# Per-group PSUM accumulation in the tensor engine's `sums_of`: matmul order, start and stop flags, and output rows of the count matmuls

A Trainium2 kernel in raw Bass, reviewed for correctness before it was run.

## The reference

~~~python
import numpy as np
import jax
import jax.numpy as jnp
def _softmax(x, axis=-1):
    return jax.nn.softmax(x, axis=axis)
def _gelu(x):
    return jax.nn.gelu(x, approximate=True)
def _silu(x):
    return jax.nn.silu(x)
def _sigmoid(x):
    return jax.nn.sigmoid(x)
def _layernorm(x, axis=-1, eps=1e-05):
    m = jnp.mean(x, axis=axis, keepdims=True)
    v = jnp.var(x, axis=axis, keepdims=True)
    return (x - m) / jnp.sqrt(v + eps)
def _scatter_add(tgt, idx, src, axis=0):
    return tgt.at[idx].add(src)
def _segment_sum(src, seg, n):
    return jax.ops.segment_sum(src, seg, n)
kernel_name = 'mk_gnn_preln_d1_gnn_r8_cac31f'
def setup_inputs(seed: int=0):
    np.random.seed(seed)
    _w = jnp.asarray
    def _rec_inputs():
        import jax
        import jax.numpy as jnp
        _gk = jax.random.key(seed)
        x = -0.0003713 + 1 * jax.random.normal(jax.random.fold_in(_gk, 1), (6250, 128), jnp.float32)
        _s = jax.random.randint(jax.random.fold_in(_gk, 2), (50000,), 0, 6250, jnp.int32)
        _d = jax.random.randint(jax.random.fold_in(_gk, 3), (50000,), 0, 6250, jnp.int32)
        _loop = jnp.arange(6250, dtype=jnp.int32)
        src = jnp.concatenate([_s, _d, _loop])
        dst = jnp.concatenate([_d, _s, _loop])
        _o = jnp.argsort(dst, stable=True)
        src = src[_o]
        dst = dst[_o]
        edge_type_8 = jax.random.randint(jax.random.fold_in(_gk, 12), (106250,), 0, 8, jnp.int32)
        return (x, src, dst, edge_type_8)
    x, src, dst, edge_type_8 = _rec_inputs()
    def _L0_gnn_setup():
        import jax, jax.numpy as jnp
        import numpy as np
        N_NODES = 12500
        N_EDGES = 75000
        DIM = 128
        NUM_RELS = 8
        key = jax.random.key(seed)
        k_x, k_ei, k_et, k_w, k_root = jax.random.split(key, 5)
        x = jax.random.normal(k_x, (N_NODES, DIM), dtype=jnp.float32)
        edge_index = jax.random.randint(k_ei, (2, N_EDGES), 0, N_NODES, dtype=jnp.int64)
        edge_type = jax.random.randint(k_et, (N_EDGES,), 0, NUM_RELS, dtype=jnp.int64)
        W = jax.random.normal(k_w, (NUM_RELS, DIM, DIM), dtype=jnp.float32) * 0.05
        W_root = jax.random.normal(k_root, (DIM, DIM), dtype=jnp.float32) * 0.05
        bias = jnp.zeros((DIM,), dtype=jnp.float32)
        return {'x': x, 'W': W, 'W_root': W_root, 'bias': bias, 'edge_index': edge_index, 'edge_type': edge_type}
    _L0_gnn_all = _L0_gnn_setup()
    _L0_gnn_in = {k: v for k, v in _L0_gnn_all.items() if k in ('W', 'W_root', 'bias')}
    del _L0_gnn_all
    return {'x': x, 'src': src, 'dst': dst, 'edge_type_8': edge_type_8, 'L0_gnn_W': _L0_gnn_in['W'], 'L0_gnn_W_root': _L0_gnn_in['W_root'], 'L0_gnn_bias': _L0_gnn_in['bias']}
def reference(x, src, dst, edge_type_8, L0_gnn_W, L0_gnn_W_root, L0_gnn_bias):
    import jax
    import jax.numpy as jnp
    def _L0_gnn_ref(x, W, W_root, bias, edge_index, edge_type):
        import jax, jax.numpy as jnp
        import numpy as np
        N_NODES = 12500
        N_EDGES = 75000
        DIM = 128
        NUM_RELS = 8
        src = edge_index[0]
        dst = edge_index[1]
        n = x.shape[0]
        num_rels = W.shape[0]
        x_j = x[src]
        out = x @ W_root + bias
        for r in range(num_rels):
            m = (edge_type == r).astype(x.dtype)
            msg = x_j @ W[r] * m[:, None]
            agg = jax.ops.segment_sum(msg, dst, num_segments=n)
            cnt = jax.ops.segment_sum(m, dst, num_segments=n)
            out = out + agg / jnp.maximum(cnt, 1.0)[:, None]
        return out
    edge_index = jnp.stack([src, dst])
    h = jnp.maximum(_layernorm(x, axis=-1), 0.0)
    x = x + _L0_gnn_ref(h, L0_gnn_W, L0_gnn_W_root, L0_gnn_bias, edge_index, edge_type_8)
    return x
_drawn_inputs = setup_inputs
def setup_inputs(seed=0):
    import zlib
    import numpy as np
    out = dict(_drawn_inputs(seed))
    spreads = {'L0_gnn_bias': (0.0, 0.1)}
    factors = {}
    for name, (base, spread) in spreads.items():
        noise = np.random.default_rng([zlib.crc32(name.encode()), seed]).standard_normal(out[name].shape)
        drawn = base * np.exp(spread * noise) if base else spread * noise
        out[name] = jnp.asarray(drawn.astype(out[name].dtype))
    for name, factor in factors.items():
        out[name] = (out[name] * factor).astype(out[name].dtype)
    return out
~~~

## The kernel before

This version passed the check below.

Parts that the change does not touch are left out, as marked.

~~~python
from contextlib import ExitStack
from math import ceil, floor, sqrt
import numpy as np
import concourse.bass as bass
from concourse import mybir
P = 128
F = 128
R = 8
N = 6250
E = 106250
WHOLE = 48
SPARE = 5
RAW = P + SPARE
TILES = WHOLE + ceil((E - WHOLE * P) / RAW)
GT = 3
GROUPS = 5
IT = GT * GROUPS
BLK = 116
ITERS = ceil(TILES / IT)
BLOCKS = ceil(N / BLK)
LAG = 2
GALL = ceil(TILES / GT)
ENDG = (ITERS - 1) * GROUPS
TAILB = range(BLOCKS - LAG - 2, BLOCKS)
ENDB = TAILB[0]
ENDI = ITERS - 2
EARLY = ENDI * GROUPS
LASTN = N - (BLOCKS - 1) * BLK
LC = N // P
REST = N - P * LC
REST_CUTS = (0, REST // 16 * 16, REST)
NORM_CUTS = [0, 4] + list(range(10, 47, 6)) + [LC + 1]
NORM_STEPS = len(NORM_CUTS) - 1
LOADS = 6
CH = BLOCKS // LOADS
BLK_CUTS = (0, BLK // 16 * 16, BLK)
RING = 5
LIVE = 4
SEG = BLK * R
RC = 126
RG = RC // GT
CHUNKS = ceil(TILES / RC)
ROWS_L = TILES - (CHUNKS - 1) * RC
PAD_DST = N
PAD_TYPE = 31
EPS = 1e-5
NODES_PER_TILE = N * RAW / E
FLAT = 6.0
PLACES = 8
# ... lines 50 to 55 left out
EDGES_L = E - start_of(TILES - 1)
WINDOWS = [window(j) for j in range(GT)]
WINN = WINDOWS[-1][1]
WIN = WINN * R
OHW = max(b - a for a, b in WINDOWS) * R
SPAN = RING * BLK
TRASH = ceil(BLOCKS * SEG / P) * P
INV_STEPS = 3
ADDS = R + 1
VW = F + 4
XG = 8
AHEAD = LAG + 3
FIRST = 2 * GROUPS
DEEP = FIRST
ZERO_CUTS = (0, 200, LIVE * BLK, SPAN + WINN)
H_STORES = 16 * (NORM_STEPS + len(REST_CUTS) - 1)
NODE_BITS = 13
NOWHERE = 1023
HOLE = float(NOWHERE << NODE_BITS)
LOOPS = 16
SLOTS = 32
ABOVE = 4096.0
LOOP_FLAG = 1024.0
PARTS = ((0, 1), (1, 2), (3, 2), (5, 2))
PART_GROUPS = [c0 * RG for c0, n in PARTS]
PART_FROM = 3
PART_ITERS = 4
STATICS = PART_FROM + PART_ITERS * (len(PARTS) - 1) + 2
CHECKS = 4 * len(PARTS) + 5
RAW_TILES = ceil(E / P)
RAW_LAST = E - (RAW_TILES - 1) * P
assert WINN == 32 and BLOCKS == ITERS and GALL * GT == TILES and GALL == ENDG + 2 and CH * LOADS == BLOCKS
assert XG * GT > IT and XG <= 2 * GROUPS and N < 1 << NODE_BITS and WHOLE >= XG * GT and RC % GT == 0 and ROWS_L % GT == 0
def rgcn(nc, x, src, dst, etype, w, w_root, bias, out):
    f32, bf16, i32 = mybir.dt.float32, mybir.dt.bfloat16, mybir.dt.int32
    ALU, ACT, AX = mybir.AluOpType, mybir.ActivationFunctionType, mybir.AxisListType
    table = nc.dram_tensor("h_table", [N, F], f32, kind="Internal").ap()
    sums = nc.dram_tensor("segment_sums", [TRASH + P, VW], f32, kind="Internal").ap()
    with ExitStack() as ctx:
        def sb(name, shape, dt=f32):
            return ctx.enter_context(nc.sbuf_tensor(name, shape, dt))
        def pb(name, shape, dt=f32):
            return ctx.enter_context(nc.psum_tensor(name, shape, dt))
        def sem(name):
            return ctx.enter_context(nc.semaphore(name))
# ... lines 101 to 143 left out
        onehot = sb("onehot", [P, IT, OHW])
        loophot = sb("loophot", [GT * SLOTS, GROUPS, WIN], bf16)
        loop_far = sb("loop_far", [GT * SLOTS, WIN])
        ring = sb("ring", [P, 2, R, SPAN + WINN])
# ... lines 148 to 163 left out
        ones = sb("ones", [P, P])
        ones_bf = sb("ones_bf", [P, P], bf16)
        flags_bf = sb("flags_bf", [GT * SLOTS, P], bf16)
        iota = sb("iota", [P, WIN])
        zeros = sb("zeros", [P, SEG])
# ... lines 169 to 200 left out
        g_c = sb("g_c", [P, R])
        acc = pb("acc", [P, GROUPS, 2, 256])
        fin = pb("fin", [P, 2, 512])
        zp = pb("zp", [P, 512])
# ... lines 205 to 230 left out
        top_full, loops_T, loop_key_ready = sem("top_full"), sem("loops_T"), sem("loop_key_ready")
        onehot_ready, loop_far_ready, loophot_ready = sem("onehot_ready"), sem("loop_far_ready"), sem("loophot_ready")
        gathered = [sem(f"gathered{j}") for j in range(2 * IT)]
        group_summed, group_added = sem("group_summed"), sem("group_added")
        passed = sem("passed")
        fold_done, summed, slot_clear = sem("fold_done"), sem("summed"), sem("slot_clear")
# ... lines 237 to 276 left out
        def run_iterations(eng, iteration, end, before_loop=lambda: None):
# ... lines 278 to 282 left out
            end()
        acc_flat = acc[:, :, :, :].rearrange("p q a w -> p (q a w)")
        leadT = acc_flat[0:RC, 1024:1024 + CHUNKS]
        baseT = acc_flat[:, 2048:2048 + CHUNKS * RG]
# ... lines 287 to 297 left out
        def _(sp):
            def rows_of(v, t, rows, chunks, w, step=RAW):
                ap = [[step, rows], [1, w]] if chunks is None else [[step, rows], [RC * step, chunks], [1, w]]
                return bass.AP(v.tensor, start_of(t), ap)
            def chunks(a, v):
                w, done = RAW + (a == 1), edges_in[a]
# ... lines 304 to 339 left out
            for step, (dest, rows, done) in enumerate(((h_all, table, h_blocks_in), (x_all, x, x_blocks_in))):
                for c in range(LOADS):
                    full = CH - (c == LOADS - 1)
                    sp.wait_ge(group_summed, step * LOADS + c + 1)
                    blocks = rows[c * CH * BLK:(c * CH + full) * BLK, :].rearrange("(b n) f -> n b f", n=BLK)
                    for a, e in zip(BLK_CUTS[:-1], BLK_CUTS[1:]):
# ... lines 346 to 387 left out
        def _(pool):
# ... lines 389 to 397 left out
            nc.gpsimd.iota(iota[:, :], [[1, WIN]], base=0, channel_multiplier=0,
                           allow_small_or_imprecise_dtypes=True).then_inc(iota_made, 1)
            nc.gpsimd.iota(laps_at[:, :], [[1, 1]], base=SPAN, channel_multiplier=SPAN,
                           allow_small_or_imprecise_dtypes=True).then_inc(laps_made, 1)
            nc.gpsimd.iota(row_at[:, :], [[RC, CHUNKS]], base=0, channel_multiplier=1,
                           allow_small_or_imprecise_dtypes=True).then_inc(rows_made, 1)
            nc.gpsimd.iota(low[:, :], [[BLK, ITERS], [0, GROUPS]], base=-BLK, channel_multiplier=0,
                           allow_small_or_imprecise_dtypes=True).then_inc(low_made, 1)
            nc.gpsimd.memset(zeros[:, :], 0.0).then_inc(zeros_made, 1)
            nc.gpsimd.memset(ones[:, :], 1.0).then_inc(ones_made, 1)
            nc.gpsimd.memset(ones_bf[:, :], 1.0).then_inc(ones_made, 1)
            nc.gpsimd.memset(flags_bf[:, :], LOOP_FLAG).then_inc(ones_made, 1)
            pool.wait_ge(src0_i, 1)
            for t in range(TILES):
                g = t // GT
                if t % GT == 0:
# ... lines 414 to 419 left out
                    if user_before(g) >= 0:
                        pool.wait_ge(group_summed, user_before(g) + 1)
                nc.gpsimd.indirect_dma_start(
                    out=hg[:, slot_of(t), :], out_offset=None, in_=x if g < XG else table,
# ... lines 424 to 426 left out
            with pool.If(general):
# ... lines 428 to 431 left out
                nc.gpsimd.iota(g_row[:, :], [[1, 1]], base=TRASH, channel_multiplier=1,
                               allow_small_or_imprecise_dtypes=True).then_inc(g_const, 1)
                pool.wait_ge(g_zeroed, 16)
                with pool.Fori(0, RAW_TILES) as t:
# ... lines 436 to 446 left out
        def _(act):
# ... lines 448 to 501 left out
            def loop_onehot(g, q, wait_for=None):
# ... lines 503 to 507 left out
                elif not isinstance(g, int) or g >= GROUPS:
                    act.wait_ge(group_summed, g - GROUPS + 1)
                if not static(g):
                    act.wait_ge(loophot_ready, g)
                nc.scalar.activation(loop_far[:, :], iota[0:GT * SLOTS, :], ACT.Abs,
                                     bias=loop_key[:, bass.ds(g, 1)], scale=-1.0).then_inc(loop_far_ready, 1)
                act.wait_ge(loop_far_ready, g + 1)
                nc.scalar.activation(loophot[:, q, :], loop_far[:, :], ACT.Relu,
                                     bias=ones[0:GT * SLOTS, 0:1], scale=-1.0).then_inc(loophot_ready, 1)
            def own_to_sbuf(b):
                if not static(b):
# ... lines 519 to 600 left out
        def _(dve):
# ... lines 602 to 818 left out
            def places_of(i, q0=0, q1=GROUPS):
                at = [dve.alloc_register(f"at{i if isinstance(i, int) else 'loop'}_{q}") for q in range(q0, q1)]
                dve.load(at, at_i[0:1, bass.ds(i, 1), q0:q1].rearrange("p a q -> p (a q)"))
                return q0 * [None] + [dve.snap(reg, donate=True, min_val=0, max_val=SPAN - 1) for reg in at]
            def onehots(i, q, n, between):
                g = i * GROUPS + q
# ... lines 825 to 835 left out
            def add_group(g, q, place, cleared_slots=None):
# ... lines 837 to 839 left out
                if not static(g):
                    dve.wait_ge(group_added, g)
                dve.wait_ge(group_summed, g + 1)
                nc.vector.tensor_tensor(ring[:, :, :, at], ring[:, :, :, at],
                                        acc[:, q, :, :].rearrange("p a (r n) -> p a r n", r=R),
                                        ALU.add).then_inc(group_added, 1)
            def finish_sums(b, groups):
# ... lines 847 to 1018 left out
            PLACE_LIMITS = ((dev[:, :], ALU.max, LIVE * BLK - WINN + 0.5), (dev[:, :], ALU.min, -0.5),
# ... lines 1020 to 1034 left out
                checks_done()
                nc.vector.tensor_reduce(bad1[:, :], bad[:, :], AX.X, ALU.max).then_inc(bad_ready, 1)
            def add_tail_roots():
                x_tail = x_all[0:BLK, TAILB[0]:, :].rearrange("p b f -> p (b f)")
                dve.wait_ge(tail_root, 1)
                nc.vector.tensor_tensor(x_tail, tail_roots, x_tail, ALU.add).then_inc(tail_root_added, 1)
            def parts_ready():
                dve.wait_ge(key_ready, len(PARTS))
                dve.wait_ge(loop_key_ready, len(PARTS))
            def in_turn(steps):
                for step in steps:
                    step()
            def make_last_block(b):
                slot = slice((b % RING) * BLK, (b % RING) * BLK + BLK)
                h_b = tail_hT[:, b - ENDB, :].unsqueeze(1).to_broadcast([P, R // 2, BLK])
                dve.wait_ge(summed, b + 1)
                dve.wait_ge(y_ready, b)
                if b == ENDB:
                    dve.wait_ge(tail_hT_ready, 1)
                for half, z_done in ((0, z_low), (1, z_high)):
                    rs = slice(half * (R // 2), (half + 1) * (R // 2))
                    dve.wait_ge(blk_made, 2 * b + half)
                    nc.vector.scalar_tensor_tensor(out=tail_own, in0=ring[:, 1, rs, slot], scalar=LOOP_FLAG / 2, in1=h_b,
                                                   op0=ALU.is_ge, op1=ALU.mult).then_inc(own_part_made, 1)
                    dve.wait_ge(z_done, b)
                    dve.wait_ge(own_part_made, 2 * b + half + 1)
                    nc.vector.tensor_tensor(blk[:, rs, :], ring[:, 0, rs, slot], tail_own, ALU.add).then_inc(blk_made, 1)
            def last_inverses(k, b, n):
                at = slice(b - ENDB, b - ENDB + n)
                dve.wait_ge(tail_cnt_T, k + 1)
                nc.vector.tensor_scalar(tail_unflag[:, at, :], tail_cntT[k], LOOP_FLAG / 2, 1.0 - LOOP_FLAG, ALU.is_ge,
                                        ALU.mult).then_inc(tail_inv_step, 1)
                dve.wait_ge(tail_inv_step, INV_STEPS * k + 1)
                nc.vector.scalar_tensor_tensor(out=tail_cnt1[:, at, :], in0=tail_cntT[k], scalar=1.0, in1=tail_unflag[:, at, :],
                                               op0=ALU.max, op1=ALU.add).then_inc(tail_inv_step, 1)
                dve.wait_ge(tail_inv_step, INV_STEPS * k + 2)
                nc.vector.reciprocal(tail_inv[:, at, :], tail_cnt1[:, at, :]).then_inc(tail_inv_step, 1)
                dve.wait_ge(tail_inv_step, INV_STEPS * (k + 1))
            def add_last_terms(b):
                x_b = x_all[0:BLK, b, :]
                dve.wait_ge(z_low, b + 1)
                if b == ENDB:
                    dve.wait_ge(tail_root_added, 1)
                for r in range(R):
                    z = fin[0:BLK, r // (R // 2), (r % (R // 2)) * F:(r % (R // 2) + 1) * F]
                    by = tail_inv[:, b - ENDB, r:r + 1]
                    if r == R // 2:
                        dve.wait_ge(z_high, b + 1)
                    if r == 0:
                        dve.wait_ge(y_ready, b)
                        nc.vector.tensor_scalar(even[:, :], z, by, None, ALU.mult).then_inc(term_added, 1)
                    else:
                        to = x_b if r % 2 else even[:, :]
                        if r > 1:
                            dve.wait_ge(term_added, terms_before(b) + r - 1)
                        nc.vector.scalar_tensor_tensor(out=to, in0=z, scalar=by, in1=to,
                                                       op0=ALU.mult, op1=ALU.add).then_inc(term_added, 1)
                dve.wait_ge(term_added, terms_before(b + 1))
                nc.vector.tensor_tensor(x_b, even[:, :], x_b, ALU.add).then_inc(y_ready, 1)
            def end():
                b0, b1, b2, b3 = TAILB
                at, at_last = places_of(ENDI), places_of(ITERS - 1, 0, GALL + 2 - (ITERS - 1) * GROUPS)
                onehots(ENDI, 0, GT, inverse_counts(b0 - 1))
                add_group(EARLY - 2, 3, at[0])
                onehots(ENDI, 1, GT, add_terms(b0 - 1, range(0, 3)))
                add_group(EARLY - 1, 4, at[1])
                finish_sums(b0, EARLY)
                finish_sums(b1, EARLY)
                in_turn(add_terms(b0 - 1, range(3, ADDS)))
                make_last_block(b0)
                add_group(EARLY, 0, at[2], 2 * b0)
                onehots(ENDI, 2, GT, [])
                last_inverses(0, b0, 2)
                add_last_terms(b0)
                onehots(ENDI, 3, GT, [])
                make_last_block(b1)
                add_group(EARLY + 1, 1, at[3])
                add_last_terms(b1)
                onehots(ENDI, 4, GT, [])
                add_group(EARLY + 2, 2, at[4])
                for q in range(2):
                    onehots(ITERS - 1, q, GT, [])
                add_group(EARLY + 3, 3, at_last[0])
                dve.wait_ge(bad_sum, 1)
                nc.vector.tensor_scalar(flag[:, :], badT, 1.0, None, ALU.min).then_inc(flag_ready, 1)
                add_group(EARLY + 4, 4, at_last[1])
                finish_sums(b2, ENDG)
                make_last_block(b2)
                add_group(ENDG, 0, at_last[2])
                last_inverses(1, b2, 1)
                add_last_terms(b2)
                add_group(ENDG + 1, 1, at_last[3])
                finish_sums(b3, GALL)
                make_last_block(b3)
                last_inverses(2, b3, 1)
                add_last_terms(b3)
            run_iterations(dve, iteration, end, parts_ready)
            dve.wait_ge(flag_ready, 1)
            general = dve.value_load(flag[0:1, 0:1], min_val=0, max_val=1)
            with dve.If(general):
                def chained(ins, k):
                    ins.then_inc(g_step, 1)
                    dve.wait_ge(g_step, k)
                    settled(dve)
                chained(nc.vector.memset(g_h[:, F:VW], 0.0), 1)
                chained(nc.vector.memset(g_h[:, F:F + 1], 1.0), 2)
                dve.wait_ge(g_const, 3)
                TILE_STEPS = 6
                def edge_tile(t):
                    s0 = 2 + t * TILE_STEPS
                    if not static(t):
                        dve.wait_ge(g_added, 16 * t)
                        settled(dve)
                    if isinstance(t, int) and t == RAW_TILES - 1:
                        nc.vector.memset(g_src[:, :], 0).then_inc(g_padded, 1)
                        nc.vector.memset(g_dst[:, :], -1).then_inc(g_padded, 1)
                        nc.vector.memset(g_typ[:, :], 0).then_inc(g_padded, 1)
                    dve.wait_ge(g_edges, 48 * (t + 1))
                    settled(dve)
                    nc.vector.tensor_copy(g_idx[:, :], g_src[:, :]).then_inc(g_idx_ready, 1)
                    chained(nc.vector.scalar_tensor_tensor(out=g_seg[:, :], in0=g_dst[:, :], scalar=float(R), in1=g_typ[:, :],
                                                           op0=ALU.mult, op1=ALU.add), s0 + 1)
                    key = g_seg[:, 0:1]
                    nc.vector.tensor_scalar(g_key[:, :], ones[:, :], key, None, ALU.mult).then_inc(g_keys, 1)
                    dve.wait_ge(g_spread, t + 1)
                    nc.vector.tensor_scalar(g_eq[:, :], fin[:, 0, 0:P], key, None, ALU.is_equal).then_inc(g_eq_ready, 1)
                    dve.wait_ge(g_eq_ready, t + 1)
                    chained(nc.vector.tensor_tensor(g_before[:, :], g_eq[:, :], g_low[:, :], ALU.mult), s0 + 2)
                    chained(nc.vector.tensor_reduce(g_col[:, 0:1], g_before[:, :], AX.X, ALU.add), s0 + 3)
                    chained(nc.vector.tensor_scalar(g_col[:, 0:1], g_col[:, 0:1], 0.5, None, ALU.is_lt), s0 + 4)
                    chained(nc.vector.scalar_tensor_tensor(out=g_col[:, 1:2], in0=key, scalar=-0.5, in1=g_col[:, 0:1],
                                                           op0=ALU.is_gt, op1=ALU.mult), s0 + 5)
                    chained(nc.vector.tensor_tensor(g_col[:, 2:3], key, g_row[:, :], ALU.subtract), s0 + 6)
                    nc.vector.scalar_tensor_tensor(out=g_put[:, :], in0=g_col[:, 1:2], scalar=g_col[:, 2:3],
                                                   in1=g_row[:, :], op0=ALU.mult, op1=ALU.add).then_inc(g_put_written, 1)
                    dve.wait_ge(g_put_written, t + 1)
                    dve.wait_ge(g_summed, t + 1)
                    settled(dve)
                    nc.vector.tensor_copy(g_v[:, :], fin[:, 1, 0:VW]).then_inc(g_put_ready, 1)
                edge_tile(0)
                with dve.Fori(1, RAW_TILES - 1) as t:
                    edge_tile(t)
                edge_tile(RAW_TILES - 1)
                def block_means(b, n, first_step):
                    dve.wait_ge(g_in, 16 * (b + 1))
                    dve.wait_ge(g_sums_in, 16 * (b + 1))
                    settled(dve)
                    chained(nc.vector.tensor_scalar(g_c[0:n, :], g_s[0:n, :, F], 1.0, None, ALU.max), first_step + 1)
                    chained(nc.vector.reciprocal(g_c[0:n, :], g_c[0:n, :]), first_step + 2)
                    for r in range(R):
                        last = nc.vector.tensor_scalar(g_s[0:n, r, 0:F], g_s[0:n, r, 0:F], g_c[0:n, r:r + 1], None, ALU.mult)
                    last.then_inc(g_means, 1)
                    dve.wait_ge(g_z, b + 1)
                    settled(dve)
                    nc.vector.tensor_tensor(g_out[0:n, :], zp[0:n, 0:F], g_x[0:n, :], ALU.add).then_inc(g_y, 1)
                steps_before = 2 + RAW_TILES * TILE_STEPS
                with dve.Fori(0, BLOCKS - 1) as b:
                    block_means(b, BLK, steps_before + 2 * b)
                block_means(BLOCKS - 1, LASTN, steps_before + 2 * (BLOCKS - 1))
        @block.tensor
        def _(pe):
            pe.wait_ge(ident_made, 2)
            pe.wait_ge(src0_f, 1)
            nc.tensor.transpose(src0T, src0_rows[:, :], ident[0:WHOLE, 0:WHOLE]).then_inc(src0_T, 1)
            pe.wait_ge(heads_ready, 2)
            pe.wait_ge(ones_made, 3)
            nc.tensor.matmul(leadT, lead[:, :, :].rearrange("p g j -> p (g j)"), e_rows[:, 1, :, 0],
                             start=True, stop=True).then_inc(base_T, 1)
            nc.tensor.matmul(baseT, ones[0:RC, :], heads[:, :, :].rearrange("p c g -> p (c g)"),
                             start=True, stop=True).then_inc(base_T, 1)
            def word_transposes(part):
                c0, n = PARTS[part]
                pe.wait_ge(words_full, part + 1)
                for k in range(n):
                    last = nc.tensor.transpose(wordsT[:, k * RC:(k + 1) * RC], words[:, k, 0:P], ident[0:RC, 0:RC])
                last.then_inc(words_T, 1)
            def loop_transposes(part):
                c0, n = PARTS[part]
                pe.wait_ge(top_full, part + 1)
                pe.wait_ge(words_sb, part + 1)
                for k in range(n):
                    for j in range(GT):
                        last = nc.tensor.matmul(loopsT[j * SLOTS:(j + 1) * SLOTS, k * RG:(k + 1) * RG],
                                                top[:, c0 + k, :], heads_of[:, :, j], start=True, stop=True,
                                                tile_position=(0, j * SLOTS))
                last.then_inc(loops_T, 1)
            word_transposes(0)
            loop_transposes(0)
            pe.wait_ge(src0_i, 1)
            pe.wait_ge(base_ready, 1)
            pe.wait_ge(minus_base_ready, 1)
            pe.wait_ge(loop_key_ready, 1)
            def count_laps():
                pe.wait_ge(laps_ready, 1)
                nc.tensor.matmul(lapsT, ones[:, 0:1], laps[:, :], start=True, stop=True).then_inc(laps_T, 1)
            def sums_of(i, q, n):
                g = i * GROUPS + q
                if not static(i):
                    pe.wait_ge(group_added, g - GROUPS + 1)
                both = acc[:, q, :, :].rearrange("p a (r n) -> p a r n", r=R)
                for j in range(n):
                    t = q * GT + j
                    a, e = WINDOWS[j]
                    hot = onehot[:, t, 0:(e - a) * R]
                    pe.wait_ge(onehot_ready, i * IT + t + 1)
                    slot = slot_of(i * IT + t)
                    if from_x(i, q):
                        pe.wait_ge(t_h_ready, i * IT + t + 1)
                    else:
                        pe.wait_ge(gathered[slot], 16 * uses_to(i * IT + t))
                    nc.tensor.matmul(both[:, 0, :, a:e], hg[:, slot, :], hot.rearrange("p (r n) -> p r n", r=R),
                                     start=(j == 0), stop=(j == n - 1), skip_group_check=True)
                    halves = hot.bitcast(bf16).rearrange("p (r n h) -> p r n h", r=R, h=2)[:, :, :, 1]
                    nc.tensor.matmul(both[:, 1, :, a:e], ones_bf[:, :], halves,
                                     start=False, stop=False, skip_group_check=True)
                pe.wait_ge(loophot_ready, g + 1)
                nc.tensor.matmul(acc[:, q, 1, :], flags_bf[:, :], loophot[:, q, :],
                                 start=False, stop=True, skip_group_check=True).then_inc(group_summed, 1)
            def own_transpose(b):
                if static(b):
                    pe.wait_ge(h_blocks_in, 16 * (LOADS * (len(BLK_CUTS) - 1) + 1))
                if not static(b):
                    pe.wait_ge(term_added, terms_before(b - 1) + 1)
                nc.tensor.transpose(ownT, h_all[0:BLK, b, :], ident[0:BLK, 0:BLK]).then_inc(own_T, 1)
            def count_transposes(b):
                at = (b % RING) * BLK
                pe.wait_ge(summed, b + 1)
                pe.wait_ge(own_sb, b + 1)
                for r in range(R):
                    last = nc.tensor.transpose(cntT[:, r:r + 1], ring[0:1, 1, r, at:at + BLK], ident[0:1, 0:1])
                last.then_inc(cnt_T, 1)
            def relations(b, r0, r1, done):
                if r0 == 0 and done is None:
                    pe.wait_ge(blk_made, 2 * b + 2)
                if not static(b) and r0 == R // 2:
                    pe.wait_ge(y_ready, b)
                for r in range(r0, r1):
                    at = (r % (R // 2)) * F
                    last = nc.tensor.matmul(fin[0:BLK, r // (R // 2), at:at + F], blk[:, r, :], w_sb[:, r, :],
                                            start=True, stop=True)
                if done is not None:
                    last.then_inc(done, 1)
            def root(n, first_one):
                nc.tensor.matmul(zp[0:n, 0:F], hT[:, 0:n], wr_sb[:, :], start=first_one, stop=False)
                return nc.tensor.matmul(zp[0:n, 0:F], ones[0:1, 0:n], bias_sb[:, :], start=False, stop=True)
            def root_of(b):
                pe.wait_ge(cnt_sb, b + 1)
                root(BLK, True).then_inc(z_root, 1)
            def iteration(i):
                b, done = block_of(i, LAG), block_of(i, LAG + 1)
                for q in range(GROUPS):
                    n = tiles_in(i, q)
                    if part_at(i, q, 3, 3) is not None:
                        pe.wait_ge(words_sb, part_at(i, q, 3, 3) + 1)
                    if part_at(i, q, 4, 0) is not None:
                        pe.wait_ge(loop_key_ready, part_at(i, q, 4, 0) + 1)
                    if static(i, STATICS - 2) and q == 3:
                        pe.wait_ge(tail_hT_ready, 1)
                    if static(i, STATICS - 1) and q == 3:
                        pe.wait_ge(tail_root_added, 1)
                    if n:
                        sums_of(i, q, n)
                    if static(i) and q == 0:
                        count_laps()
                    if static(i, 2) and q == 0:
                        pe.wait_ge(at_ready, 1)
                        pe.wait_ge(consts_in, 48)
                    if q == 0 and done is not None:
                        relations(done, R // 2 - 1, R // 2, z_low)
                        root_of(done)
                    if q == 1 and done is not None:
                        relations(done, R // 2, R, z_high)
                    if b is not None:
                        if q == 2:
                            own_transpose(b)
                        if q == 3:
                            count_transposes(b)
                        if q == 4:
                            relations(b, 0, R // 2 - 1, None)
                    if static(i, STATICS - 2) and q == 1:
                        tail_transposes()
                    if static(i, STATICS - 1) and q == 1:
                        tail_products()
                    if part_at(i, q, 3, 1) is not None:
                        pe.wait_ge(group_added, i * GROUPS + q - 2)
                        word_transposes(part_at(i, q, 3, 1))
                    if part_at(i, q, 3, 3) is not None:
                        pe.wait_ge(group_added, i * GROUPS + q - 2)
                        loop_transposes(part_at(i, q, 3, 3))
            def check_sum():
                pe.wait_ge(loop_key_ready, len(PARTS))
            def tail_transposes():
                pe.wait_ge(group_added, (STATICS - 2) * GROUPS - 1)
                for k, b in enumerate(TAILB):
                    last = nc.tensor.transpose(tailT[:, k * BLK:(k + 1) * BLK], h_all[0:BLK, b, :], ident[0:BLK, 0:BLK])
                last.then_inc(tail_T, 1)
            def tail_products():
                pe.wait_ge(group_added, (STATICS - 1) * GROUPS - 1)
                for k, b in enumerate(TAILB):
                    to = tail_roots[:, k * F:(k + 1) * F]
                    nc.tensor.matmul(to, tail_hT[:, k, :], wr_sb[:, :], start=True, stop=False)
                    last = nc.tensor.matmul(to, ones[0:1, 0:BLK], bias_sb[:, :], start=False, stop=True)
                last.then_inc(tail_root, 1)
            def tail_counts(k, b, n):
                pe.wait_ge(summed, b + n)
                for j in range(n):
                    at = ((b + j) % RING) * BLK
                    for r in range(R):
                        last = nc.tensor.transpose(tail_cntT[k][:, j, r:r + 1], ring[0:1, 1, r, at:at + BLK], ident[0:1, 0:1])
                last.then_inc(tail_cnt_T, 1)
            def last_relations(b):
                pe.wait_ge(blk_made, 2 * b + 1)
                pe.wait_ge(y_ready, b)
                relations(b, 0, R // 2, z_low)
                pe.wait_ge(blk_made, 2 * b + 2)
                relations(b, R // 2, R, z_high)
            def end():
                b0, b1, b2, b3 = TAILB
                relations(b0 - 1, R // 2 - 1, R // 2, z_low)
                root_of(b0 - 1)
                relations(b0 - 1, R // 2, R, z_high)
                sums_of(ENDI, 0, GT)
                tail_counts(0, b0, 2)
                last_relations(b0)
                sums_of(ENDI, 1, GT)
                sums_of(ENDI, 2, GT)
                last_relations(b1)
                sums_of(ENDI, 3, GT)
                pe.wait_ge(tail_inv_step, 2)
                sums_of(ENDI, 4, GT)
                pe.wait_ge(bad_ready, 1)
                pe.wait_ge(group_added, EARLY + 3)
                nc.tensor.matmul(badT, bad1[:, :], ones[:, 0:1], start=True, stop=True).then_inc(bad_sum, 1)
                sums_of(ITERS - 1, 0, GT)
                tail_counts(1, b2, 1)
                last_relations(b2)
                sums_of(ITERS - 1, 1, GT)
                tail_counts(2, b3, 1)
                last_relations(b3)
            run_iterations(pe, iteration, end, check_sum)
            pe.wait_ge(flag_ready, 1)
            general = pe.value_load(flag[0:1, 0:1], min_val=0, max_val=1)
            with pe.If(general):
                with pe.Fori(0, RAW_TILES) as t:
                    pe.wait_ge(g_keys, t + 1)
                    nc.tensor.matmul(fin[:, 0, 0:P], g_key[:, :], ident[:, :], start=True, stop=True).then_inc(g_spread, 1)
                    pe.wait_ge(g_eq_ready, t + 1)
                    pe.wait_ge(g_gathered, 16 * (t + 1))
                    nc.tensor.matmul(fin[:, 1, 0:VW], g_eq[:, :], g_h[:, :], start=True, stop=True).then_inc(g_summed, 1)
                def block_out(b, n):
                    pe.wait_ge(g_own, b + 1)
                    nc.tensor.transpose(zp[:, 0:n], h_own[0:n, :], ident[0:n, 0:n]).then_inc(g_own_T, 1)
                    pe.wait_ge(g_means, b + 1)
                    for r in range(R):
                        at = (r % (R // 2)) * BLK
                        last = nc.tensor.transpose(fin[:, r // (R // 2), at:at + n], g_s[0:n, r, 0:F], ident[0:n, 0:n])
                    last.then_inc(g_T, 1)
                    pe.wait_ge(g_own_sb, b + 1)
                    pe.wait_ge(g_means_sb, R * (b + 1))
                    for r in range(R):
                        nc.tensor.matmul(zp[0:n, 0:F], blk[:, r, 0:n], w_sb[:, r, :], start=(r == 0), stop=False)
                    root(n, False).then_inc(g_z, 1)
                with pe.Fori(0, BLOCKS - 1) as b:
                    block_out(b, BLK)
                block_out(BLOCKS - 1, LASTN)
_INS = ["x", "src", "dst", "edge_type_8", "L0_gnn_W", "L0_gnn_W_root", "L0_gnn_bias"]
def kernel(**inputs):
    import concourse.bacc as bacc
    from concourse.bass_utils import run_bass_kernel_spmd as run
    nc = bacc.Bacc("TRN2", target_bir_lowering=False, num_devices=1)
    arrays, args = {}, []
    for name in _INS:
        a = np.ascontiguousarray(inputs[name])
        arrays[f"in_{name}"] = a
        args.append(nc.dram_tensor(f"in_{name}", a.shape, mybir.dt.from_np(a.dtype), kind="ExternalInput").ap())
    out = nc.dram_tensor("out_0", (N, F), mybir.dt.float32, kind="ExternalOutput").ap()
    rgcn(nc, *args, out)
    r = run(nc, [arrays], core_ids=[0])
    return r.results[0]["out_0"]
~~~

## The change

The self-loop flag matmul moves to the front of each group. It covers all 128 partitions and all 256 count columns, so it can open the bank's accumulation with `start=True`, and every later matmul of the group adds to it or fills cleared columns. The edge counts are later read from partition 0 only, so each count matmul now uses a single stationary column, `ones_bf[:, 0:1]`, and writes one row. That makes its weight load far smaller. The group's `group_summed` increment moves to the last count matmul.

~~~diff
--- before.py
+++ after.py
@@ -1231,8 +1231,11 @@
                 g = i * GROUPS + q
                 if not static(i):
                     pe.wait_ge(group_added, g - GROUPS + 1)
                 both = acc[:, q, :, :].rearrange("p a (r n) -> p a r n", r=R)
+                pe.wait_ge(loophot_ready, g + 1)
+                nc.tensor.matmul(acc[:, q, 1, :], flags_bf[:, :], loophot[:, q, :],
+                                 start=True, stop=False, skip_group_check=True)
                 for j in range(n):
                     t = q * GT + j
                     a, e = WINDOWS[j]
                     hot = onehot[:, t, 0:(e - a) * R]
@@ -1242,15 +1245,13 @@
                         pe.wait_ge(t_h_ready, i * IT + t + 1)
                     else:
                         pe.wait_ge(gathered[slot], 16 * uses_to(i * IT + t))
                     nc.tensor.matmul(both[:, 0, :, a:e], hg[:, slot, :], hot.rearrange("p (r n) -> p r n", r=R),
-                                     start=(j == 0), stop=(j == n - 1), skip_group_check=True)
+                                     start=False, stop=False, skip_group_check=True)
                     halves = hot.bitcast(bf16).rearrange("p (r n h) -> p r n h", r=R, h=2)[:, :, :, 1]
-                    nc.tensor.matmul(both[:, 1, :, a:e], ones_bf[:, :], halves,
-                                     start=False, stop=False, skip_group_check=True)
-                pe.wait_ge(loophot_ready, g + 1)
-                nc.tensor.matmul(acc[:, q, 1, :], flags_bf[:, :], loophot[:, q, :],
-                                 start=False, stop=True, skip_group_check=True).then_inc(group_summed, 1)
+                    last = nc.tensor.matmul(both[0:1, 1, :, a:e], ones_bf[:, 0:1], halves,
+                                            start=False, stop=(j == n - 1), skip_group_check=True)
+                last.then_inc(group_summed, 1)
             def own_transpose(b):
                 if static(b):
                     pe.wait_ge(h_blocks_in, 16 * (LOADS * (len(BLK_CUTS) - 1) + 1))
                 if not static(b):
~~~

## The check

The check is the build for the chip, then a run in the instruction-level simulator with its race detector on. The run must end, and the outputs must be finite and agree with the reference within bounds. The ways it can end:

A. it passes
B. a data race: two accesses to the same memory (SBUF, PSUM or DRAM) that nothing orders, a PSUM bank conflict among them
C. a semaphore race: a wait that different increments can meet, or an increment or clear that is not ordered with a wait and can change what the wait sees
D. deadlock or hang: instructions wait on each other for ever, whether the build finds the cycle, the simulator stops, or the run times out
E. NaN or inf turns up in an output or on the way
F. wrong values: finite, but they differ from the reference by more than the check allows
G. a read of memory that was never written or still holds another tile's data, or an access out of bounds
H. the build refuses the kernel: no space, an operand or instruction that the hardware rules do not allow, or a check of the builder such as low-precision accumulation
I. the chip stops the program with an error

## The review, before the run

**Bank layout and accumulate bits.** `acc` is `[P, GROUPS, 2, 256]` in fp32, so each `q` occupies 2 × 256 × 4 = 2048 bytes, exactly one bank. The flag matmul has `flags_bf` `[96, 128]` as stationary operand. It writes all 128 partitions and all 256 columns of half 1 with `start=True`.

The Trainium skill's PSUM page says that a starting matmul clears the written-bits over the whole 2 KiB bank, on the quadrants it writes. All four quadrants are cleared here. In half 0 the first sum matmul on a column therefore overwrites, and overlapping windows add. The old version already relied on bank-wide clearing: its only `start=True` covered window 0 of half 0, yet the later windows and all of half 1 used `start=False`. Half 0 gets the same window union as before, so there is no new unwritten column.

**One-row count matmuls.** Stationary `[128, 1]`, moving `[128, R, e-a]` and output `[1, R, e-a]` agree. The bits of these columns are already set by the flag matmul, so the counts add. M=1 is already used by `lapsT`. Partitions 1 to 127 of half 1 now hold only 1024 × flag.

The visible readers tolerate this. `make_last_block` tests `ring[:, 1, rs, slot]` against `LOOP_FLAG / 2`, which is 512, and a missing count cannot change that result. `count_transposes` and `tail_counts` both read `ring[0:1, 1, r, at:at + BLK]`. Partition 0 still holds 1024 × flag + count, exact in fp32.

**Deadlock.** Only the position of `pe.wait_ge(loophot_ready, g + 1)` changed. No matmul inside `sums_of` increments anything before the final `group_summed`, both before and after the change. Reordering waits with no signal between them adds no dependency.

**Counts.** There is one `group_summed` increment per call and `n` is nonzero, because of `if n:` in `iteration` and because `end` passes `GT`, so `last` is always bound. `loophot_ready` still rises once per group.

**Buffer reuse.** ACT rewrites `loophot[:, q, :]` after `group_summed >= g - GROUPS + 1`. That increment now comes later than the flag matmul, and PE completes in order. `onehot` and `hg` are last read at or before the signalling matmul. `flags_bf` is covered by `ones_made >= 3`.

**Bank reuse against DVE.** `pe.wait_ge(group_added, g - GROUPS + 1)` still precedes the first write. `add_group` still waits for `group_summed >= g + 1`, and PE order covers the matmuls that carry no increment.

**Temporary tenants of the banks.** The first write to a bank no longer follows `onehot_ready` or `t_h_ready`, so any tenant that those waits protected implicitly would now race.
- `leadT` (column 1024) is in bank 2 and `baseT` (2048) is in bank 4. PE waits for `base_ready` and `minus_base_ready` before the loop.
- The first word and loop transposes are followed by waits for `words_sb` and `loop_key_ready`.
- Later word transposes run after a `group_added` threshold and have a `words_sb` wait before the next `sums_of` at that place. Loop transposes have the `loop_key_ready` wait.
- `tailT` and `tail_roots` are covered by `tail_hT_ready` and `tail_root_added` before `q == 3`.
- In `end`, `pe.wait_ge(tail_inv_step, 2)` stands before `sums_of(ENDI, 4, GT)`.

All of these waits sit outside `sums_of` and ahead of it, so they still precede the moved matmul.

**Builder.** `skip_group_check=True` is on every matmul of the group. The old code also left some columns of half 0 without a `stop=True`. The PSUM page says that the closing flag has no effect on the chip.

**Numerics.** The order of addition in half 0 is unchanged, and half 1 adds integers.

**Least trust.** The steady-state DVE code that builds `blk` from `ring[:, 1]` is not shown. If it used the count on partitions other than 0, the values would be wrong. The tail version and the partition-0 transposes argue against that. Second is an unshown preamble reader of `leadT` or `baseT` that runs after its ready signal.

Chances: A 87%, B 4%, C 1%, D 1%, E 1%, F 4%, G 1%, H 1%, I 0%.

Forecast: A

## The result

The version passed the check. It also gave the right result on a Trainium2 chip.

## An earlier try

An earlier version of this change read memory that it had not written, or went out of bounds:

~~~text
RuntimeError: Attempt to read data for psum tensor acc (id: 1) accessed memory that's partially uninitialized
~~~

From that version to this one:

~~~diff
--- before.py
+++ after.py
@@ -1226,36 +1226,37 @@
             pe.wait_ge(loop_key_ready, 1)
             def count_laps():
                 pe.wait_ge(laps_ready, 1)
                 nc.tensor.matmul(lapsT, ones[:, 0:1], laps[:, :], start=True, stop=True).then_inc(laps_T, 1)
             def sums_of(i, q, n):
                 g = i * GROUPS + q
                 if not static(i):
                     pe.wait_ge(group_added, g - GROUPS + 1)
                 both = acc[:, q, :, :].rearrange("p a (r n) -> p a r n", r=R)
+                pe.wait_ge(loophot_ready, g + 1)
+                nc.tensor.matmul(acc[:, q, 1, :], flags_bf[:, :], loophot[:, q, :],
+                                 start=True, stop=False, skip_group_check=True)
                 for j in range(n):
                     t = q * GT + j
                     a, e = WINDOWS[j]
                     hot = onehot[:, t, 0:(e - a) * R]
                     pe.wait_ge(onehot_ready, i * IT + t + 1)
                     slot = slot_of(i * IT + t)
                     if from_x(i, q):
                         pe.wait_ge(t_h_ready, i * IT + t + 1)
                     else:
                         pe.wait_ge(gathered[slot], 16 * uses_to(i * IT + t))
                     nc.tensor.matmul(both[:, 0, :, a:e], hg[:, slot, :], hot.rearrange("p (r n) -> p r n", r=R),
-                                     start=(j == 0), stop=(j == n - 1), skip_group_check=True)
+                                     start=False, stop=False, skip_group_check=True)
                     halves = hot.bitcast(bf16).rearrange("p (r n h) -> p r n h", r=R, h=2)[:, :, :, 1]
-                    nc.tensor.matmul(both[0:1, 1, :, a:e], ones_bf[:, 0:1], halves,
-                                     start=False, stop=False, skip_group_check=True)
-                pe.wait_ge(loophot_ready, g + 1)
-                nc.tensor.matmul(acc[:, q, 1, :], flags_bf[:, :], loophot[:, q, :],
-                                 start=False, stop=True, skip_group_check=True).then_inc(group_summed, 1)
+                    last = nc.tensor.matmul(both[0:1, 1, :, a:e], ones_bf[:, 0:1], halves,
+                                            start=False, stop=(j == n - 1), skip_group_check=True)
+                last.then_inc(group_summed, 1)
             def own_transpose(b):
                 if static(b):
                     pe.wait_ge(h_blocks_in, 16 * (LOADS * (len(BLK_CUTS) - 1) + 1))
                 if not static(b):
                     pe.wait_ge(term_added, terms_before(b - 1) + 1)
                 nc.tensor.transpose(ownT, h_all[0:BLK, b, :], ident[0:BLK, 0:BLK]).then_inc(own_T, 1)
             def count_transposes(b):
                 at = (b % RING) * BLK
                 pe.wait_ge(summed, b + 1)
~~~

## Which parts matter

Each of these was run through the same check:

- the change without its part at lines 1246 to 1252 (from `start=(j == 0), stop=(j == n - 1), skip_group_check=True)`) of the kernel before: passed the check

## Why

**Row 0 of half 1, and partitions 1 to 31.** This is the place where a small slip did break the kernel. The earlier try already had the one-row count matmul `both[0:1, 1, :, a:e]`, but kept the flag matmul last with `start=False`. It stopped with "Attempt to read data for psum tensor acc (id: 1) accessed memory that's partially uninitialized".

The PSUM page of the Trainium skill gives the likely reason: a matmul write sets the written-bit for the whole 32-partition quadrant in each column, although only its own rows get data. The count write marked partitions 0 to 31 as written while filling only partition 0. The 128-row flag matmul then had to add in partitions 1 to 31, where nothing had been written. The message names the tensor but not the instruction, so the reader is an inference. The flag matmul fits best, because it covers all of half 1 before DVE reads the bank.

The passing version turns the order round:

`nc.tensor.matmul(acc[:, q, 1, :], flags_bf[:, :], loophot[:, q, :], start=True, stop=False, ...)`

It fills all 128 partitions and 256 columns with data and sets every bit in half 1. A later count matmul adds to row 0, and no later matmul of the group names another row of half 1.

**Half 0.** Each `q` is one 2 KiB bank, so the flag matmul's `start=True` also clears the bits of half 0. The first sum matmul on a column overwrites all 128 rows, and overlapping windows then add. `start=False` on the sums is therefore enough, and with the trailing flag matmul gone it is also needed. Had `start=(j == 0)` stayed while the trailing flag matmul went, the first sum would have cleared half 1's bits, and the counts would have overwritten the flags of row 0 in their columns (not run).

**The run with a part left out.** That version has the leading flag matmul, the old `start=(j == 0)`, full-row counts and the trailing flag matmul. It passed. The flag was thus issued twice but counted once: the second start cleared half 1's bits although it addresses half 0. Without that, the flag would be 2048 where `tail_unflag` takes off 1023. The run also shows that the earlier `pe.wait_ge(loophot_ready, g + 1)` and the earlier first write to the bank cause neither a hang nor a detected race. It does not test one-row counts, since it keeps full rows.

**Bank and operand reuse.** `pe.wait_ge(group_added, g - GROUPS + 1)` still precedes the first write. The waits for temporary tenants, such as `pe.wait_ge(tail_inv_step, 2)`, stand before the call to `sums_of`. The single `last.then_inc(group_summed, 1)` sits on the last matmul. The TensorE page of the Trainium skill says matmuls finish in program order, so the increment covers the flag matmul's read of `loophot` and every sum.

**Counts missing on rows 1 to 127.** The transposes shown read `ring[0:1, 1, r, ...]`, and the tail compares other rows only with `LOOP_FLAG / 2`. The pass supports this for the lines left out as well, on the inputs used.

**Not settled.** The runs do not show whether `skip_group_check=True` is needed, or what the earlier try would have computed past its first error.

## On a chip

The version gave the right result on a Trainium2 chip, which agrees with the bank-wide clearing in the PSUM page; it does not test the quadrant-wise setting of bits. The earlier order was not run on a chip; by that page the addition onto stale rows raises no error there, so the simulator's uninitialised-read stop is the earlier warning.

## The review in hindsight

The forecast was right. The deciding step was to see that the flag matmul clears the whole bank and that "The bits of these columns are already set by the flag matmul, so the counts add". Following `ring` to its partition-0 readers answered the question of the missing rows for the code shown; the lines left out stayed the review's point of least trust. The list of bank tenants tested the moved first write, and the run with a part left out, which puts the leading flag matmul in front of the old loop, bears it out.

One thing was left unsaid. The review ties the counts to the bits that the flag matmul sets, but does not say that the narrowing needs the move: a one-row count ahead of a full-height matmul without the starting flag marks partitions 1 to 31 as written without filling them, which is the pattern of the failed earlier try. The review checked the new order, which is what the change uses, without saying that the old order does not work with one-row counts. Comparing the rows of `both[0:1, 1, :, a:e]` with those of the flag matmul would have shown it.

## What to carry to other kernels

When a matmul in a shared PSUM accumulation is narrowed to fewer output rows, check every later matmul on the same columns that writes more rows of the same 32-partition quadrant: it may add onto rows that were never filled. Check that the matmul with the starting flag comes before the others of its group and covers every quadrant that they write, and look at any other starting flag used in that bank while the group is open: it clears the bits of all columns on the quadrants it writes. For each matmul, write down which bits it clears, which it sets and which bytes it fills, because the three sets can differ.
